# Clean-up of an attention plus expert-choice FFN kernel: renamed constants, an unused constant tile and two semaphores dropped, and the TensorE step schedule rewritten as plain branches

A Trainium2 kernel in raw Bass, reviewed for correctness before it was run.

## The reference

~~~python
import numpy as np
import jax
import jax.numpy as jnp
def _softmax(x, axis=-1):
    return jax.nn.softmax(x, axis=axis)
def _gelu(x):
    return jax.nn.gelu(x, approximate=True)
def _silu(x):
    return jax.nn.silu(x)
def _sigmoid(x):
    return jax.nn.sigmoid(x)
def _layernorm(x, axis=-1, eps=1e-05):
    m = jnp.mean(x, axis=axis, keepdims=True)
    v = jnp.var(x, axis=axis, keepdims=True)
    return (x - m) / jnp.sqrt(v + eps)
def _scatter_add(tgt, idx, src, axis=0):
    return tgt.at[idx].add(src)
def _segment_sum(src, seg, n):
    return jax.ops.segment_sum(src, seg, n)
kernel_name = 'mk_xattn_ffn_d1_seqx_r4_665f51'
def setup_inputs(seed: int=0):
    np.random.seed(seed)
    _w = jnp.asarray
    def _rec_inputs():
        import jax
        import jax.numpy as jnp
        _rk = jax.random.key(seed)
        x = -0.0003929 + 0.9999 * jax.random.normal(jax.random.fold_in(_rk, 1), (16, 256, 256), jnp.float32)
        _lenS = 256 - jax.random.randint(jax.random.fold_in(_rk, 7), (16,), 0, max(1, 256 // 4) + 1, jnp.int32)
        _lenS2 = 256 - jax.random.randint(jax.random.fold_in(_rk, 8), (16,), 0, max(1, 256 // 4) + 1, jnp.int32)
        _ctx_1024P = jax.random.normal(jax.random.fold_in(_rk, 11), (16, 16, 256), jnp.float32)
        _ctx_1024c = jax.random.dirichlet(jax.random.fold_in(_rk, 511), 0.3 * jnp.ones((16,), jnp.float32), (16, 256))
        _ctx_1024t = jnp.einsum('bsk,bkd->bsd', _ctx_1024c, _ctx_1024P)
        _ctx_1024t = _ctx_1024t * jax.lax.rsqrt(jnp.mean(jnp.square(_ctx_1024t)) + 1e-12) * 0.953939
        ctx_1024 = 2.81802e-05 + 1.00001 * (_ctx_1024t + 0.3 * jax.random.normal(jax.random.fold_in(_rk, 611), (16, 256, 256), jnp.float32))
        return (x, ctx_1024)
    x, ctx_1024 = _rec_inputs()
    def _L0_xattn_setup():
        import jax, jax.numpy as jnp
        import numpy as np
        key = jax.random.key(seed)
        ks = jax.random.split(key, 9)
        B, S, D = (8, 512, 256)
        Qd = Kd = Vd = 256
        s = 1.0 / np.sqrt(D)
        return {'query': jax.random.normal(ks[0], (B, S, D), jnp.float32), 'key': jax.random.normal(ks[1], (B, S, D), jnp.float32), 'value': jax.random.normal(ks[2], (B, S, D), jnp.float32), 'Wq': jax.random.normal(ks[3], (D, Qd), jnp.float32) * s, 'bq': jnp.zeros((Qd,), jnp.float32), 'Wk': jax.random.normal(ks[4], (D, Kd), jnp.float32) * s, 'bk': jnp.zeros((Kd,), jnp.float32), 'Wv': jax.random.normal(ks[5], (D, Vd), jnp.float32) * s, 'bv': jnp.zeros((Vd,), jnp.float32)}
    _L0_xattn_all = _L0_xattn_setup()
    _L0_xattn_in = {k: v for k, v in _L0_xattn_all.items() if k in ('Wq', 'bq', 'Wk', 'bk', 'Wv', 'bv')}
    del _L0_xattn_all
    def _L0_ffn_setup():
        import jax, jax.numpy as jnp
        import numpy as np
        B, L, H, E, FF, C = (4, 512, 256, 8, 1024, 2)
        key = jax.random.key(seed)
        ks = jax.random.split(key, 6)
        s = 0.02
        return {'x': jax.random.normal(ks[0], (B, L, H), dtype=jnp.float32), 'Wg': jax.random.normal(ks[1], (H, E), dtype=jnp.float32) * s, 'W1': jax.random.normal(ks[2], (E, H, FF), dtype=jnp.float32) * s, 'b1': jnp.zeros((E, FF), dtype=jnp.float32), 'W2': jax.random.normal(ks[3], (E, FF, H), dtype=jnp.float32) * s, 'b2': jnp.zeros((E, H), dtype=jnp.float32)}
    _L0_ffn_all = _L0_ffn_setup()
    _L0_ffn_in = {k: v for k, v in _L0_ffn_all.items() if k in ('Wg', 'W1', 'b1', 'W2', 'b2')}
    del _L0_ffn_all
    return {'x': x, 'ctx_1024': ctx_1024, 'L0_xattn_Wq': _L0_xattn_in['Wq'], 'L0_xattn_bq': _L0_xattn_in['bq'], 'L0_xattn_Wk': _L0_xattn_in['Wk'], 'L0_xattn_bk': _L0_xattn_in['bk'], 'L0_xattn_Wv': _L0_xattn_in['Wv'], 'L0_xattn_bv': _L0_xattn_in['bv'], 'L0_ffn_Wg': _L0_ffn_in['Wg'], 'L0_ffn_W1': _L0_ffn_in['W1'], 'L0_ffn_b1': _L0_ffn_in['b1'], 'L0_ffn_W2': _L0_ffn_in['W2'], 'L0_ffn_b2': _L0_ffn_in['b2']}
def reference(x, ctx_1024, L0_xattn_Wq, L0_xattn_bq, L0_xattn_Wk, L0_xattn_bk, L0_xattn_Wv, L0_xattn_bv, L0_ffn_Wg, L0_ffn_W1, L0_ffn_b1, L0_ffn_W2, L0_ffn_b2):
    import jax
    import jax.numpy as jnp
    def _L0_xattn_ref(query, key, value, Wq, bq, Wk, bk, Wv, bv):
        import jax, jax.numpy as jnp
        import numpy as np
        Q = jnp.einsum('bsd,de->bse', query, Wq) + bq
        K = jnp.einsum('bsd,de->bse', key, Wk) + bk
        V = jnp.einsum('bsd,de->bse', value, Wv) + bv
        scale = 1.0 / jnp.sqrt(jnp.asarray(K.shape[-1], Q.dtype))
        scores = jnp.einsum('bqe,bke->bqk', Q, K) * scale
        attn = jax.nn.softmax(scores, axis=-1)
        return jnp.einsum('bqk,bkv->bqv', attn, V)
    def _L0_ffn_ref(x, Wg, W1, b1, W2, b2):
        import jax, jax.numpy as jnp
        import numpy as np
        B, L, H, E, FF, C = (4, 512, 256, 8, 1024, 2)
        b, l, h = x.shape
        e = Wg.shape[1]
        n = b * l
        k = min(max(int(n * C / e), 1), n)
        xt = x.reshape(n, h)
        S = jax.nn.sigmoid(xt @ Wg).T
        G, I = jax.lax.top_k(S, k)
        ex = xt[I]
        hid = jax.nn.gelu(jnp.einsum('ekh,ehf->ekf', ex, W1) + b1[:, None, :], approximate=False)
        out = (jnp.einsum('ekf,efh->ekh', hid, W2) + b2[:, None, :]) * G[..., None]
        new_x = jnp.zeros_like(xt).at[I.reshape(-1)].add(out.reshape(-1, h))
        return new_x.reshape(b, l, h)
    x = x + _L0_xattn_ref(_layernorm(x, axis=-1), ctx_1024, ctx_1024, L0_xattn_Wq, L0_xattn_bq, L0_xattn_Wk, L0_xattn_bk, L0_xattn_Wv, L0_xattn_bv)
    x = x + _L0_ffn_ref(_layernorm(x, axis=-1), L0_ffn_Wg, L0_ffn_W1, L0_ffn_b1, L0_ffn_W2, L0_ffn_b2)
    return x
_drawn_inputs = setup_inputs
def setup_inputs(seed=0):
    import zlib
    import numpy as np
    out = dict(_drawn_inputs(seed))
    spreads = {'L0_xattn_bq': (0.0, 0.319),
     'L0_xattn_bk': (0.0, 0.8),
     'L0_xattn_bv': (0.0, 0.1),
     'L0_ffn_b1': (0.0, 0.286),
     'L0_ffn_b2': (0.0, 0.1)}
    factors = {}
    for name, (base, spread) in spreads.items():
        noise = np.random.default_rng([zlib.crc32(name.encode()), seed]).standard_normal(out[name].shape)
        drawn = base * np.exp(spread * noise) if base else spread * noise
        out[name] = jnp.asarray(drawn.astype(out[name].dtype))
    for name, factor in factors.items():
        out[name] = (out[name] * factor).astype(out[name].dtype)
    return out
~~~

## The kernel before

This version passed the check below.

Parts that the change does not touch are left out, as marked.

~~~python
import math
from contextlib import ExitStack
import numpy as np
import concourse.bass as bass
from concourse import mybir
F32 = mybir.dt.float32
F16 = mybir.dt.float16
BF16 = mybir.dt.bfloat16
I32 = mybir.dt.int32
ALU = mybir.AluOpType
ACT = mybir.ActivationFunctionType
AX = mybir.AxisListType
P = 128
def build(nc, x_d, ctx_d, wq_d, bq_d, wk_d, bk_d, wv_d, bv_d, wg_d, w1_d, b1_d, w2_d, b2_d, out_d):
    B, S, D = x_d.shape
    E, _, FF = w1_d.shape
    N = B * S
    K = max(N * 2 // E, 1)
    NT = N // P
    TP = 4
    NP = NT // TP
    PT_ = TP * P
    DC = D // P
    FC = FF // P
    KT = K // P
    SC = S // P
    EPS = 1e-5
    XS = 4.0
    AS = 16.0
    QS = XS * AS
    PS = 4096.0
    FS = 256.0
    SCORE = 1.0 / (QS * QS * math.sqrt(D))
    BITS = 30
    ROUNDS = BITS // 2
    UNROLL = 5
    HOTS = 4
    KEEP = 5
    SPLIT = 2
    NOWHERE = float(N)
    with ExitStack() as stack:
        def sb(name, shape, dt=F32):
            return stack.enter_context(nc.sbuf_tensor(name, shape, dt))
        def sem(name):
            return stack.enter_context(nc.semaphore(name))
        rows_d = nc.dram_tensor("rows_d", [N, D + E], F32).ap()
        ident = sb("ident", [P, P])
        ones16 = sb("ones16", [P, P], BF16)
        before16 = sb("before16", [P, P], BF16)
        same16 = sb("same16", [P, P], BF16)
        apart = sb("apart", [P, P], I32)
        onesf = sb("onesf", [P, P])
        pick = sb("pick", [P, E])
        order16 = sb("order16", [P, 4, P], BF16)
        iota16 = sb("iota16", [P, P, NT], BF16)
        iota8 = sb("iota8", [P, NT, KT])
        tileno = sb("tileno", [P, NT, KT])
# ... lines 58 to 70 left out
        b2_bc = sb("b2_bc", [P, E, D])
        xres = sb("xres", [P, NT, D])
        ctx = sb("ctx", [P, TP, D])
        xn = sb("xn", [P, TP, D])
        xn2 = sb("xn2", [P, TP, D])
        st1 = sb("st1", [P, TP, 6]); mv1 = sb("mv1", [P, TP, 2])
        rstd1 = sb("rstd1", [P, TP]); nmr1 = sb("nmr1", [P, TP])
        st2 = sb("st2", [P, TP, 6]); mv2 = sb("mv2", [P, TP, 2])
        rstd2 = sb("rstd2", [P, TP]); nmr2 = sb("nmr2", [P, TP])
        xT = [sb(f"xT{i}", [P, DC, PT_], F16) for i in "hl"]
        cT = [sb(f"cT{i}", [P, DC, PT_], F16) for i in "hl"]
        qT = [sb(f"qT{i}", [P, DC, PT_], F16) for i in "hl"]
        kT = [sb(f"kT{i}", [P, DC, PT_], F16) for i in "hl"]
        v = [sb(f"v{i}", [P, TP, D], F16) for i in "hl"]
        prob = sb("prob", [P, TP, S])
        pT = [sb(f"pT{i}", [P, SC, PT_], F16) for i in "hl"]
        nmax = sb("nmax", [P, TP]); nbias = sb("nbias", [P, TP])
        rsum = sb("rsum", [P, TP]); rinv = sb("rinv", [P, TP]); rinvs = sb("rinvs", [P, TP])
        xn2T = sb("xn2T", [P, DC, PT_])
        logit = sb("logit", [P, NT, E])
        gate = sb("gate", [P, NT, E])
        HT = NT // 2
        keyT = sb("keyT", [P, 2, P])
        junk = sb("junk", [P, 4, 2, P], BF16)
        steps = sb("steps", [P, 3], I32)
        trial = sb("trial", [P, 3], I32)
        cand = sb("cand", [P, 4])
        cnt = sb("cnt", [P, 3], BF16)
# ... lines 99 to 111 left out
        ids_s = sb("ids_s", [P, KT], I32)
        ex = sb("ex", [P, KT, D + E])
        ge = sb("ge", [P, KT])
        exT = [sb(f"exT{i}", [P, DC, K], F16) for i in "hl"]
        w1r = sb("w1r", [P, DC, FF]); w2r = sb("w2r", [P, FC, D])
        w1 = [sb(f"w1{i}", [P, DC, FF], F16) for i in "hl"]
        w2 = [sb(f"w2{i}", [P, FC, D], F16) for i in "hl"]
        b1e = sb("b1e", [P, FC])
        b2e = sb("b2e", [P, D])
        g32 = sb("g32", [P, 2, PT_])
        hid = [xres[:, i * NT // 2:(i + 1) * NT // 2, :].bitcast(F16).rearrange("p t d -> p (t d)")
               .rearrange("p (f k) -> p f k", f=FC) for i in range(2)]
        yt = sb("yt", [P, 2, D])
        yo = sb("yo", [P, KT, D])
        bank = [stack.enter_context(nc.psum_tensor(f"bank{i}", [P, 2, 512], F32)) for i in range(4)]
        A_, B_, C_, D_ = bank
        names = """ld_x0 ld_x1 ld_x2 ld_w ld_wg ld_b ld_bv ld_b2 ld_ctx const0 const1 const2 const3 and_s same_s
            w_hi_s w_lo_s b_tr b_col b_qk
            ln1_st ln1_mv ln1_eps ln1_rstd ln1_mr ln1_nmr xn_rdy xbv
            x_tr x_hi x_lo c_tr c_hi c_lo q_mm q_hi q_lo k_mm k_hi k_lo v_mm v_hi v_lo
            s_mm s_max s_nb s_exp s_ri s_ris p_tr p_hi p_lo o_mm o_ev
            ln2_st ln2_mv ln2_eps ln2_rstd ln2_mr ln2_nmr xn2_rdy st_x1 st_xn
            x2_tr x2_ev l_mm l_ev
            gate_r st_gate key_tr key_ev init_s srch_tr srch_cmp srch_mm srch_sel srch_base srch_step
            kq_s kq_mm above_s tot_s pref_mm pos_a pos_s split_i early_s
            lo_s hot_s hie_s hi_s val_s id_mm id_ev ids_s_ idss_s gat_a gat_b ge_s ex_tr ex_hi ex_lo
            ld_w1 ld_w2 w1_hi_s w1_lo_s w2_hi_s w2_lo_s b1e_s b2e_s
            h_mm h_g h_hi h_lo y_mm y_t y_o sc_done tick_g tick_s tick_a""".split()
        s = {n: sem(n) for n in names}
        block = stack.enter_context(nc.Block())
        MID0, MID1 = 3, NP - 3
        def phase_a(engine, body):
            for n in range(MID0):
                body(n, n)
            with engine.Fori(MID0, MID1 + 1) as n:
                body(n, None)
            for n in range(MID1 + 1, NP + 2):
                body(n, n)
        def runs(n, k, shift):
            return k is None or 0 <= k - shift < NP
        def half(a, h):
            return a[:, :, h * 2 * P:(h + 1) * 2 * P]
        def by_half(b, h):
            return b[:, h, :].rearrange("p (c k) -> p c k", c=2)
        def tiles(n):
            return bass.ds(n * TP, TP)
        @block.sync
        def _(sp):
# ... lines 160 to 165 left out
            for i, w_d in enumerate((wq_d, wk_d, wv_d)):
                sp.dma_start(w_raw[:, i], w_d.rearrange("(c p) e -> p c e", p=P)).then_inc(s["ld_w"], 16)
            sp.dma_start(brow[0:NB1, :], b1_d.rearrange("e (f p) -> (e f) p", p=P)).then_inc(s["ld_b"], 16)
            sp.dma_start(brow[NB1:NB1 + DC, :], bq_d.rearrange("(f p) -> f p", p=P)).then_inc(s["ld_b"], 16)
# ... lines 170 to 174 left out
            def body(n, k):
                if runs(n, k, -1):
                    sp.wait_ge(s["c_tr"], n + 1)
                    sp.dma_start(ctx[:, :, :], cv[:, tiles(n + 1), :]).then_inc(s["ld_ctx"], 16)
                if k == 0:
                    sp.dma_start(xres[:, 2 * TP:NT, :], xv[:, 2 * TP:NT, :]).then_inc(s["ld_x2"], 16)
                if k == 1:
                    for e in range(E):
                        sp.dma_start(b2_bc[:, e, :], b2_d[e, :].partition_broadcast(P)).then_inc(s["ld_b2"], 16)
                    sp.dma_start(w1r[:, :, :], w1_d[0].rearrange("(c p) f -> p c f", p=P)).then_inc(s["ld_w1"], 16)
                    sp.dma_start(w2r[:, :, :], w2_d[0].rearrange("(c p) f -> p c f", p=P)).then_inc(s["ld_w2"], 16)
                if runs(n, k, 2):
                    sp.wait_ge(s["xn2_rdy"], TP * (n - 1))
                    sp.dma_start(rv[:, tiles(n - 2), 0:D], xn2[:, :, :]).then_inc(s["st_xn"], 16)
                if runs(n, k, 1):
                    sp.wait_ge(s["o_ev"], TP * n)
                    sp.dma_start(ov[:, tiles(n - 1), :], xres[:, tiles(n - 1), :]).then_inc(s["st_x1"], 16)
            phase_a(sp, body)
            sp.wait_ge(s["gate_r"], 1)
            sp.dma_start(rv[:, :, D:D + E], gate[:, :, :]).then_inc(s["st_gate"], 16)
            with sp.Fori(1, E) as e:
                sp.wait_ge(s["w1_lo_s"], 4 * e)
                sp.dma_start(w1r[:, :, :], w1_d[bass.ds(e, 1)].rearrange("o (c p) f -> p (o c) f", p=P)).then_inc(s["ld_w1"], 16)
                sp.wait_ge(s["w2_lo_s"], 4 * e)
                sp.dma_start(w2r[:, :, :], w2_d[bass.ds(e, 1)].rearrange("o (c p) f -> p (o c) f", p=P)).then_inc(s["ld_w2"], 16)
            sp.wait_ge(s["sc_done"], 16 * KT * E)
            sp.wait_ge(s["st_x1"], 16 * NP)
            sp.wait_ge(s["st_xn"], 16 * NP)
            sp.wait_ge(s["st_gate"], 16)
        @block.gpsimd
        def _(pool):
# ... lines 206 to 209 left out
            pool.affine_select(out=ident[:], in_=ident[:], compare_op=ALU.not_equal, fill=1.0, base=0,
                               pattern=[[-1, P]], channel_multiplier=1).then_inc(s["const1"], 1)
            pool.affine_select(out=before16[:], in_=before16[:], compare_op=ALU.is_gt, fill=0.0, base=0,
                               pattern=[[1, P]], channel_multiplier=-1).then_inc(s["const1"], 1)
            pool.affine_select(out=pick[:], in_=pick[:], compare_op=ALU.not_equal, fill=1.0, base=0,
                               pattern=[[-1, E]], channel_multiplier=1).then_inc(s["const1"], 1)
            pool.memset(mhalf[:], -0.5).then_inc(s["const1"], 1)
            pool.memset(eps[:], EPS).then_inc(s["const1"], 1)
            pool.memset(minus[:], -1.0).then_inc(s["const1"], 1)
            pool.memset(ones16[:], 1.0).then_inc(s["const1"], 1)
            pool.memset(onesf[:], 1.0).then_inc(s["const1"], 1)
            def ln_scale(mv, rstd, nmr, a, c, tl):
                pool.tensor_tensor(rstd[:, tl], mv[:, tl, 1], eps[:, tl], ALU.add).then_inc(s[a + "_eps"], 1)
                pool.wait_ge(s[a + "_eps"], c + 1)
                pool.tensor_tensor(rstd[:, tl], rstd[:, tl], mhalf[:, tl], ALU.pow).then_inc(s[a + "_rstd"], 1)
                pool.wait_ge(s[a + "_rstd"], c + 1)
                pool.tensor_tensor(nmr[:, tl], mv[:, tl, 0], rstd[:, tl], ALU.mult).then_inc(s[a + "_mr"], 1)
                pool.wait_ge(s[a + "_mr"], c + 1)
                pool.tensor_tensor(nmr[:, tl], nmr[:, tl], minus[:, tl], ALU.mult).then_inc(s[a + "_nmr"], 1)
# ... lines 229 to 234 left out
            def add_bv(n):
                pool.wait_ge(s["xn_rdy"], TP * (n + 1))
                pool.tensor_tensor(xres[:, tiles(n), :], xres[:, tiles(n), :], bv_bc[:], ALU.add).then_inc(s["xbv"], 1)
            pool.wait_ge(s["const1"], 6)
            ln1(0, True)
            pool.wait_ge(s["ld_bv"], 16 * TP)
            add_bv(0)
            def body(n, k):
                if runs(n, k, -1):
                    ln1(n + 1)
                    add_bv(n + 1)
                if runs(n, k, 1):
                    for h in range(2):
                        pool.wait_ge(s["ln2_mv"], TP * (n - 1) + 2 * h + 2)
                        if k != 1 and h == 0:
                            pool.wait_ge(s["xn2_rdy"], TP * (n - 1))
                        ln_scale(mv2, rstd2, nmr2, "ln2", 2 * (n - 1) + h, slice(2 * h, 2 * h + 2))
                if k == 1:
                    pool.iota(apart[:], [[1, P]], base=P, channel_multiplier=-1).then_inc(s["const2"], 1)
                    pool.iota(iota8[:], [[0, NT], [1, KT]], base=0, channel_multiplier=0, allow_small_or_imprecise_dtypes=True).then_inc(s["const2"], 1)
                    pool.iota(tileno[:], [[1, NT], [0, KT]], base=0, channel_multiplier=0, allow_small_or_imprecise_dtypes=True).then_inc(s["const2"], 1)
                    pool.iota(partno[:], [[0, 1]], base=0, channel_multiplier=1, allow_small_or_imprecise_dtypes=True).then_inc(s["const2"], 1)
            phase_a(pool, body)
            pool.iota(iota16[:], [[1, P], [0, NT]], base=0, channel_multiplier=0, allow_small_or_imprecise_dtypes=True).then_inc(s["const3"], 1)
            rows_out = out_d.rearrange("b s d -> (b s) d")
            def gather(e, first):
                pool.wait_ge(s["ids_s_"], e + 1)
                if not first:
                    pool.wait_ge(s["ex_tr"], 4 * e)
                    pool.wait_ge(s["ge_s"], e)
                    pool.wait_ge(s["tick_g"], e)
                pool.tensor_tensor(pool_tick[:, 0:1], eps[:, 0:1], eps[:, 0:1], ALU.add).then_inc(s["tick_g"], 1)
                for t in range(KT):
                    pool.indirect_dma_start(out=ex[:, t, :], out_offset=None, in_=rows_d,
                                            in_offset=bass.IndirectOffsetOnAxis(ap=ids[:, t:t + 1], axis=0)
                                            ).then_inc(s["gat_a"] if t < KT // 2 else s["gat_b"], 16)
            def scatter(e, first):
                if not first:
                    pool.wait_ge(s["sc_done"], 16 * KT * e)
                for t in range(KT):
                    pool.wait_ge(s["y_o"], KT * e + t + 1)
                    if not first:
                        pool.wait_ge(s["tick_s"], KT * (e - 1) + t + 1)
                    pool.tensor_tensor(pool_tick[:, t + 1:t + 2], eps[:, 0:1], eps[:, 0:1], ALU.add).then_inc(s["tick_s"], 1)
                    pool.indirect_dma_start(out=rows_out, out_offset=bass.IndirectOffsetOnAxis(ap=ids_s[:, t:t + 1], axis=0),
                                            in_=yo[:, t, :], in_offset=None, compute_op=ALU.add).then_inc(s["sc_done"], 16)
            pool.wait_ge(s["st_xn"], 16 * NP)
            pool.wait_ge(s["st_gate"], 16)
            gather(0, True)
            pool.wait_ge(s["st_x1"], 16 * NP)
            gather(1, False)
            scatter(0, True)
# ... lines 287 to 291 left out
        def _(act):
            def hi(dst, src, mm, done, count, scale=1.0, bias=0.0, func=ACT.Identity):
                act.wait_ge(s[mm], count)
                act.activation(dst, src, func, bias=bias, scale=scale).then_inc(s[done], 1)
            def apply_ln(dst, rstd, nmr, a, n, done):
                for t in range(TP):
                    if t % 2 == 0:
                        act.wait_ge(s[a + "_nmr"], 2 * n + t // 2 + 1)
                    act.activation(dst[:, t, :], xres[:, bass.ds(n * TP + t, 1), :].rearrange("p o d -> p (o d)"), ACT.Identity,
                                   bias=nmr[:, t:t + 1], scale=rstd[:, t:t + 1]).then_inc(s[done], 1)
            def w1_hi(e, c):
                act.activation(w1[0][:, c], w1r[:, c], ACT.Copy, scale=FS).then_inc(s["w1_hi_s"], 1)
# ... lines 304 to 316 left out
            def body(n, k):
# ... lines 318 to 336 left out
                if runs(n, k, 0):
                    act.wait_ge(s["v_mm"], n + 1)
                    if k != 0:
                        act.wait_ge(s["o_mm"], TP * n)
                    act.activation(v[0][:], A_[:].rearrange("p a (b d) -> p (a b) d", d=D), ACT.Identity).then_inc(s["v_hi"], 1)
                if runs(n, k, 2):
                    for h in range(2):
                        act.wait_ge(s["x2_tr"], 2 * (n - 2) + h + 1)
                        if k != 2 and h == 0:
                            act.wait_ge(s["l_mm"], 2 * (n - 2))
                        act.activation(half(xn2T, h), by_half(C_, h), ACT.Copy).then_inc(s["x2_ev"], 1)
                if runs(n, k, -1):
                    hi(xT[0][:], D_[:], "x_tr", "x_hi", n + 2, scale=XS)
# ... lines 350 to 364 left out
            phase_a(act, body)
            act.wait_ge(s["l_ev"], NP)
            act.activation(gate[:], logit[:], ACT.Sigmoid).then_inc(s["gate_r"], 1)
            act.wait_ge(s["key_tr"], 1)
            act.activation(keyT[:], A_[:, 0, 0:2 * P].rearrange("p (a b) -> p a b", a=2), ACT.Sigmoid).then_inc(s["key_ev"], 1)
            def ex_hi(e, i):
                act.wait_ge(s["ex_tr"], 4 * e + i + 1)
                act.activation(exT[0][:, i % 2, (i // 2) * 512:(i // 2 + 1) * 512], D_[:, i % 2, :],
                               ACT.Copy, scale=XS).then_inc(s["ex_hi"], 1)
            def layer1(e, first):
                act.wait_ge(s["b1e_s"], e + 1)
                if first:
                    act.activation(act_tick[:], eps[:, 0:1], ACT.Gelu).then_inc(s["tick_a"], 1)
                for u in range(2 * FC):
                    h, f = u // FC, u % FC
                    if first and u == SPLIT:
                        ex_hi(0, 2)
                        ex_hi(0, 3)
                    act.wait_ge(s["h_mm"], 2 * FC * e + u + 1)
                    src = bank[(u % 4) // 2][:, u % 2, :]
                    if not (first and u < 2):
                        act.wait_ge(s["h_lo"], 2 * FC * e + u - 1)
                    act.activation(g32[:, u % 2, :], src, ACT.Gelu, bias=b1e[:, f:f + 1],
                                   scale=1.0 / (XS * FS)).then_inc(s["h_g"], 1)
                    if not first and f == 0:
                        act.wait_ge(s["y_mm"], KT * (e - 1) + (KT // 2) * (h + 1))
                    act.activation(hid[0][:, f, h * 512:(h + 1) * 512], src, ACT.Gelu, bias=b1e[:, f:f + 1],
                                   scale=1.0 / (XS * FS)).then_inc(s["h_hi"], 1)
            def layer2(e, first, last):
                act.wait_ge(s["ge_s"], e + 1)
                if not first:
                    act.wait_ge(s["sc_done"], 16 * KT * e)
                if not last:
                    act.wait_ge(s["ld_w1"], 16 * (e + 2))
                for t in range(KT):
                    if not last and t < DC:
                        w1_hi(e + 1, t)
                    act.wait_ge(s["y_t"], KT * e + t + 1)
                    act.activation(yo[:, t, :], yt[:, t % 2, :], ACT.Copy, scale=ge[:, t:t + 1]).then_inc(s["y_o"], 1)
                    if not last and t < 4:
                        ex_hi(e + 1, t)
            for i in range(2):
                ex_hi(0, i)
            act.wait_ge(s["st_x1"], 16 * NP)
            layer1(0, True)
            layer2(0, True, False)
# ... lines 411 to 416 left out
        def _(dve):
            def stats(n, st, mv, a, h):
# ... lines 419 to 423 left out
                for t in (2 * h, 2 * h + 1):
                    dve.bn_aggr(mv[:, t, :], st[:, t, :]).then_inc(s[a + "_mv"], 1)
            def lo(dst, src, hi_, ready, count, done, scale=None):
                dve.wait_ge(s[ready], count)
                if scale is None:
                    dve.tensor_tensor(dst, src, hi_, ALU.subtract).then_inc(s[done], 1)
                else:
                    dve.scalar_tensor_tensor(dst, src, scale, hi_, ALU.mult, ALU.subtract).then_inc(s[done], 1)
            def w1_lo(e, j):
                c, half = j // 2, slice((j % 2) * (FF // 2), (j % 2 + 1) * (FF // 2))
                dve.wait_ge(s["w1_hi_s"], DC * e + c + 1)
                dve.scalar_tensor_tensor(w1[1][:, c, half], w1r[:, c, half], FS, w1[0][:, c, half],
                                         ALU.mult, ALU.subtract).then_inc(s["w1_lo_s"], 1)
            def search_constants():
                dve.wait_ge(s["const2"], 4)
                dve.tensor_scalar(apart[:], apart[:], E - 1, None, ALU.bitwise_and).then_inc(s["and_s"], 1)
                dve.wait_ge(s["and_s"], 1)
                dve.tensor_scalar(same16[:], apart[:], 0.0, None, ALU.is_equal).then_inc(s["same_s"], 1)
                dve.wait_ge(s["same_s"], 1)
                dve.wait_ge(s["const1"], 8)
                dve.tensor_tensor(order16[:, 0], same16[:], before16[:], ALU.mult).then_inc(s["early_s"], 1)
                dve.tensor_copy(order16[:, 1:4], same16[:, :].unsqueeze(1).broadcast_to([P, 3, P])).then_inc(s["early_s"], 1)
                for c in range(3):
                    dve.memset(steps[:, c:c + 1], (c + 1) << (BITS - 2)).then_inc(s["init_s"], 1)
                    dve.memset(trial[:, c:c + 1], (c + 1) << (BITS - 2)).then_inc(s["init_s"], 1)
                dve.memset(cand[:, 3:4], 0.0).then_inc(s["init_s"], 1)
            dve.wait_ge(s["ld_x0"], 16)
            for h in range(2):
                stats(0, st1, mv1, "ln1", h)
            lo(w_lo[:].rearrange("p a b c -> p (a b c)"), w_raw[:].rearrange("p a b c -> p (a b c)"), w_hi[:].rearrange("p a b c -> p (a b c)"), "w_hi_s", 1, "w_lo_s", AS)
            lo(xT[1][:], D_[:], xT[0][:], "x_hi", 1, "x_lo", XS)
            dve.wait_ge(s["b_col"], 1)
            dve.tensor_scalar(bqk[:], bcol[:, NB1:], QS, None, ALU.mult).then_inc(s["b_qk"], 1)
            dve.wait_ge(s["b_qk"], 1)
            def x1_stats(n, k, h):
                if k != 1 and h == 0:
                    dve.wait_ge(s["ln2_nmr"], 2 * (n - 1))
                dve.wait_ge(s["o_ev"], TP * (n - 1) + 2 * h + 2)
                stats(n - 1, st2, mv2, "ln2", h)
            def body(n, k):
                if runs(n, k, 0):
                    lo(cT[1][:], C_[:], cT[0][:], "c_hi", n + 1, "c_lo", XS)
                if runs(n, k, -1):
                    dve.wait_ge(s["ln1_nmr"], 2 * (n + 1))
                    if k == 0 or k == 1:
                        dve.wait_ge(s[("ld_x1", "ld_x2")[k]], 16)
                    for h in range(2):
                        stats(n + 1, st1, mv1, "ln1", h)
                if runs(n, k, 0):
                    for c in range(DC):
                        dve.wait_ge(s["q_hi"], DC * n + c + 1)
                        dve.scalar_tensor_tensor(qT[1][:, c, :], A_[:, c, :], bqk[:, c:c + 1], qT[0][:, c, :], ALU.add, ALU.subtract).then_inc(s["q_lo"], 1)
                if runs(n, k, 1):
                    dve.wait_ge(s["s_exp"], TP * n)
                    dve.reciprocal(rinv[:], rsum[:]).then_inc(s["s_ri"], 1)
                    dve.wait_ge(s["s_ri"], n)
                    dve.tensor_scalar(rinvs[:], rinv[:], 1.0 / QS, None, ALU.mult).then_inc(s["s_ris"], 1)
                if runs(n, k, 0):
                    for c in range(DC):
                        dve.wait_ge(s["k_hi"], DC * n + c + 1)
                        dve.scalar_tensor_tensor(kT[1][:, c, :], D_[:, c, :], bqk[:, DC + c:DC + c + 1], kT[0][:, c, :], ALU.add, ALU.subtract).then_inc(s["k_lo"], 1)
                if runs(n, k, 1):
                    for h in range(2):
                        lo(half(pT[1], h), by_half(B_, h), half(pT[0], h), "p_hi", 2 * (n - 1) + h + 1, "p_lo")
                if runs(n, k, 1):
                    dve.wait_ge(s["xbv"], n)
                    dve.wait_ge(s["s_ris"], n)
                    for t in range(TP):
                        if t % 2 == 0:
                            dve.wait_ge(s["o_mm"], TP * (n - 1) + t + 2)
                        xt = xres[:, bass.ds((n - 1) * TP + t, 1), :].rearrange("p o d -> p (o d)")
                        dve.scalar_tensor_tensor(xt, B_[:, t // 2, (t % 2) * D:(t % 2 + 1) * D], rinvs[:, t:t + 1], xt,
                                                 ALU.mult, ALU.add).then_inc(s["o_ev"], 1)
                        if k == NP and t % 2 == 1:
                            x1_stats(n, k, t // 2)
                if runs(n, k, 0):
                    lo(v[1][:], A_[:].rearrange("p a (b d) -> p (a b) d", d=D), v[0][:], "v_hi", n + 1, "v_lo")
                if runs(n, k, -1):
                    lo(xT[1][:], D_[:], xT[0][:], "x_hi", n + 2, "x_lo", XS)
                if runs(n, k, 2) and k not in (NP - 1, NP):
                    dve.wait_ge(s["l_mm"], 2 * (n - 1))
                    dve.tensor_copy(logit[:, tiles(n - 2), :].rearrange("p (h t) e -> p h (t e)", h=2), C_[:, :, 0:2 * E]).then_inc(s["l_ev"], 1)
                if runs(n, k, 1) and k != NP:
                    for h in range(2):
                        x1_stats(n, k, h)
                if runs(n, k, 2) and k == NP:
                    dve.wait_ge(s["l_mm"], 2 * (n - 1))
                    dve.tensor_copy(logit[:, tiles(n - 2), :].rearrange("p (h t) e -> p h (t e)", h=2), C_[:, :, 0:2 * E]).then_inc(s["l_ev"], 1)
                if k == NP:
                    for j in range(4):
                        w1_lo(0, j)
                    search_constants()
                if runs(n, k, 0):
                    for h in range(2):
                        tl = slice(2 * h, 2 * h + 2)
                        dve.wait_ge(s["s_mm"], 2 * n + h + 1)
                        dve.tensor_reduce(nmax[:, tl], B_[:, h, :].rearrange("p (b k) -> p b k", k=S), AX.X, ALU.max, negate=True).then_inc(s["s_max"], 1)
                        if k != 0 and h == 0:
                            dve.wait_ge(s["s_exp"], TP * n)
                        dve.wait_ge(s["s_max"], 2 * n + h + 1)
                        dve.tensor_scalar(nbias[:, tl], nmax[:, tl], SCORE, math.log(PS), ALU.mult, ALU.add).then_inc(s["s_nb"], 1)
                if runs(n, k, 2) and k == NP - 1:
                    dve.wait_ge(s["l_mm"], 2 * (n - 1))
                    dve.tensor_copy(logit[:, tiles(n - 2), :].rearrange("p (h t) e -> p h (t e)", h=2), C_[:, :, 0:2 * E]).then_inc(s["l_ev"], 1)
            phase_a(dve, body)
            dve.wait_ge(s["init_s"], 7)
            dve.wait_ge(s["key_ev"], 1)
            with dve.Fori(0, ROUNDS // UNROLL) as i:
                for j in range(UNROLL):
                    r = i * UNROLL + j
                    dve.wait_ge(s["srch_tr"], r)
                    for c in range(3):
                        dve.tensor_scalar(junk[:, c], keyT[:], trial[:, c:c + 1].bitcast(F32), None, ALU.is_ge, ALU.add,
                                          accum_out=cnt[:, c:c + 1]).then_inc(s["srch_cmp"], 1)
                    dve.tensor_scalar(steps[:], steps[:], 2, None, ALU.logical_shift_right).then_inc(s["srch_step"], 1)
                    dve.wait_ge(s["srch_step"], r + 1)
                    dve.wait_ge(s["srch_mm"], r + 1)
                    dve.scalar_tensor_tensor(cand[:, 0:3], A_[:, 1, 0:3], float(K), trial[:].bitcast(F32), ALU.is_ge, ALU.mult).then_inc(s["srch_sel"], 1)
                    dve.wait_ge(s["srch_sel"], r + 1)
                    dve.tensor_reduce(cand[:, 3:4], cand[:], AX.X, ALU.max).then_inc(s["srch_base"], 1)
                    dve.wait_ge(s["srch_base"], r + 1)
                    dve.tensor_tensor(trial[:], steps[:], cand[:, 3:4].bitcast(I32).broadcast_to([P, 3]), ALU.bitwise_or).then_inc(s["srch_tr"], 1)
            dve.tensor_scalar(kth_q[:], pick[:], cand[:, 3:4], None, ALU.mult).then_inc(s["kq_s"], 1)
            for a, op in enumerate((ALU.is_gt, ALU.is_equal)):
                for h in range(2):
# ... lines 549 to 556 left out
            dve.scalar_tensor_tensor(place[:].rearrange("p a t e -> p (a t e)"), B_[:, 0, :], NOWHERE,
                                     above[:].rearrange("p a t e -> p (a t e)"), ALU.subtract, ALU.mult).then_inc(s["pos_a"], 1)
            dve.wait_ge(s["pos_a"], 1)
            dve.scalar_tensor_tensor(pos[:].rearrange("p t e -> p (t e)"), place[:, 0].rearrange("p t e -> p (t e)"), NOWHERE,
                                     place[:, 1].rearrange("p t e -> p (t e)"), ALU.add, ALU.add).then_inc(s["pos_s"], 1)
            dve.wait_ge(s["pos_s"], 1)
            dve.tensor_scalar(loi[:], pos[:], P - 1, None, ALU.bitwise_and).then_inc(s["split_i"], 1)
            dve.tensor_scalar(hii[:], pos[:], int(math.log2(P)), None, ALU.logical_shift_right).then_inc(s["split_i"], 1)
            dve.wait_ge(s["split_i"], 2)
            def places(e, first):
# ... lines 567 to 673 left out
        def _(pe):
# ... lines 675 to 700 left out
            NR = NB1 + 2 * DC
# ... lines 702 to 726 left out
            def attend(n, k):
                pe.wait_ge(s["v_lo"], n)
                for t in range(TP):
                    if t % 2 == 0:
                        pe.wait_ge(s["p_lo"], 2 * (n - 1) + t // 2 + 1)
                    pairs(B_[:, t // 2, (t % 2) * D:(t % 2 + 1) * D], lambda a, c: pT[a][:, c, t * P:(t + 1) * P],
                          lambda b, c: v[b][:, (t // SC) * SC + c, :], SC).then_inc(s["o_mm"], 1)
            def transpose_x1(n, k):
                if k is not None and k >= NP:
                    pe.wait_ge(s["l_ev"], n - 2)
                for h in range(2):
                    pe.wait_ge(s["xn2_rdy"], TP * (n - 2) + 2 * h + 2)
                    half_T(C_, xn2, h).then_inc(s["x2_tr"], 1)
            def transpose_x(n, k):
                pe.wait_ge(s["k_lo"], DC * (n + 1))
                x_transposes(n + 1)
            def router(n, k):
                if k == 2:
                    pe.wait_ge(s["ld_wg"], 16)
                for t in range(TP):
# ... lines 747 to 751 left out
                    if t % 2 == 1:
                        last.then_inc(s["l_mm"], 1)
            def score(n, k):
                pe.wait_ge(s["q_lo"], DC * (n + 1))
                pe.wait_ge(s["k_lo"], DC * (n + 1))
                for t in range(TP):
                    if k != 0 and t % 2 == 0:
                        pe.wait_ge(s["o_ev"], TP * (n - 1) + t + 2)
                    b0 = (t // SC) * S
                    last = pairs(B_[:, t // 2, (t % 2) * S:(t % 2 + 1) * S], lambda a, e: qT[a][:, e, t * P:(t + 1) * P],
                                 lambda b, e: kT[b][:, e, b0:b0 + S], DC)
                    if t % 2 == 1:
                        last.then_inc(s["s_mm"], 1)
            def transpose_ctx(n, k):
                pe.wait_ge(s["ld_ctx"], 16 * (n + 2))
                if k is None or k >= 2:
                    pe.wait_ge(s["l_ev"], n - 1)
                transposes(C_, ctx, 0, TP).then_inc(s["c_tr"], 1)
            STEPS = ((project_qk, 0), (transpose_p, 1), (project_v, 0), (attend, 1), (transpose_x1, 2), (transpose_x, -1),
                     (router, 2), (score, 0), (transpose_ctx, -1))
            LAST = ((project_qk, 0), (transpose_p, 1), (project_v, 0), (attend, 1), (transpose_x1, 2), (score, 0), (router, 2))
            AFTER = ((transpose_p, 1), (attend, 1), (transpose_x1, 2), (router, 2))
            def body(n, k):
                for step, shift in LAST if k == NP - 1 else AFTER if k is not None and k >= NP else STEPS:
                    if runs(n, k, shift):
                        step(n, k)
            phase_a(pe, body)
            pe.wait_ge(s["l_ev"], NP)
            for h in range(2):
                last = pe.transpose(A_[:, 0, h * P:(h + 1) * P], logit[:, h * HT:(h + 1) * HT, :].rearrange("p t e -> p (t e)"), ident[:])
            last.then_inc(s["key_tr"], 1)
            pe.wait_ge(s["same_s"], 1)
            with pe.Fori(0, ROUNDS // UNROLL) as i:
                for j in range(UNROLL):
                    r = i * UNROLL + j
                    pe.wait_ge(s["srch_cmp"], 3 * (r + 1))
                    pe.matmul(A_[:, 1, 0:3], same16[:], cnt[:], start=True, stop=True).then_inc(s["srch_mm"], 1)
            pe.wait_ge(s["kq_s"], 1)
            pe.wait_ge(s["key_ev"], 1)
            pe.matmul(A_[:, 0, 0:E], onesf[:], kth_q[:], start=True, stop=True).then_inc(s["kq_mm"], 1)
            pe.wait_ge(s["tot_s"], 4)
            pe.wait_ge(s["early_s"], 2)
# ... lines 794 to 797 left out
            pe.wait_ge(s["above_s"], 2)
            pe.matmul(B_[:, 0, :], before16[:], above[:].rearrange("p a t e -> p (a t e)"), start=False, stop=True).then_inc(s["pref_mm"], 1)
            def list_of(e, first, to=D_):
                pe.wait_ge(s["val_s"], 2 * (e + 1))
                if not first:
# ... lines 803 to 808 left out
            def rows_T(e, i):
                pe.wait_ge(s["gat_a"] if i < 2 else s["gat_b"], 8 * KT * (e + 1))
                if i >= 2:
                    pe.wait_ge(s["ex_lo"], 4 * e + i - 1)
# ... lines 813 to 854 left out
INS = ["x", "ctx_1024", "L0_xattn_Wq", "L0_xattn_bq", "L0_xattn_Wk", "L0_xattn_bk", "L0_xattn_Wv", "L0_xattn_bv",
       "L0_ffn_Wg", "L0_ffn_W1", "L0_ffn_b1", "L0_ffn_W2", "L0_ffn_b2"]
def kernel(**inputs):
# ... lines 858 to 861 left out
    for name in INS:
        a = np.ascontiguousarray(inputs[name])
        arrays[f"in_{name}"] = a
        args.append(nc.dram_tensor(f"in_{name}", a.shape, mybir.dt.from_np(a.dtype), kind="ExternalInput").ap())
    out = nc.dram_tensor("out", inputs["x"].shape, F32, kind="ExternalOutput").ap()
# ... lines 867 to 870 left out
~~~

## The change

The revision tidies the raw-engine kernel without meaning to change its arithmetic or schedule. It removes the `ones16` tile and the `h_g` and `tick_a` semaphores as unused, and lowers the matching `const1` wait. `PT_` becomes `PAIR`, and a shadowing local `half` becomes `cols`. The TensorE tables `STEPS`, `LAST` and `AFTER` become one `body` of conditional calls, and long lines are wrapped.

~~~diff
--- before.py
+++ after.py
@@ -18,9 +18,9 @@
     K = max(N * 2 // E, 1)
     NT = N // P
     TP = 4
     NP = NT // TP
-    PT_ = TP * P
+    PAIR = TP * P
     DC = D // P
     FC = FF // P
     KT = K // P
     SC = S // P
@@ -44,9 +44,8 @@
         def sem(name):
             return stack.enter_context(nc.semaphore(name))
         rows_d = nc.dram_tensor("rows_d", [N, D + E], F32).ap()
         ident = sb("ident", [P, P])
-        ones16 = sb("ones16", [P, P], BF16)
         before16 = sb("before16", [P, P], BF16)
         same16 = sb("same16", [P, P], BF16)
         apart = sb("apart", [P, P], I32)
         onesf = sb("onesf", [P, P])
@@ -76,18 +75,18 @@
         st1 = sb("st1", [P, TP, 6]); mv1 = sb("mv1", [P, TP, 2])
         rstd1 = sb("rstd1", [P, TP]); nmr1 = sb("nmr1", [P, TP])
         st2 = sb("st2", [P, TP, 6]); mv2 = sb("mv2", [P, TP, 2])
         rstd2 = sb("rstd2", [P, TP]); nmr2 = sb("nmr2", [P, TP])
-        xT = [sb(f"xT{i}", [P, DC, PT_], F16) for i in "hl"]
-        cT = [sb(f"cT{i}", [P, DC, PT_], F16) for i in "hl"]
-        qT = [sb(f"qT{i}", [P, DC, PT_], F16) for i in "hl"]
-        kT = [sb(f"kT{i}", [P, DC, PT_], F16) for i in "hl"]
+        xT = [sb(f"xT{i}", [P, DC, PAIR], F16) for i in "hl"]
+        cT = [sb(f"cT{i}", [P, DC, PAIR], F16) for i in "hl"]
+        qT = [sb(f"qT{i}", [P, DC, PAIR], F16) for i in "hl"]
+        kT = [sb(f"kT{i}", [P, DC, PAIR], F16) for i in "hl"]
         v = [sb(f"v{i}", [P, TP, D], F16) for i in "hl"]
         prob = sb("prob", [P, TP, S])
-        pT = [sb(f"pT{i}", [P, SC, PT_], F16) for i in "hl"]
+        pT = [sb(f"pT{i}", [P, SC, PAIR], F16) for i in "hl"]
         nmax = sb("nmax", [P, TP]); nbias = sb("nbias", [P, TP])
         rsum = sb("rsum", [P, TP]); rinv = sb("rinv", [P, TP]); rinvs = sb("rinvs", [P, TP])
-        xn2T = sb("xn2T", [P, DC, PT_])
+        xn2T = sb("xn2T", [P, DC, PAIR])
         logit = sb("logit", [P, NT, E])
         gate = sb("gate", [P, NT, E])
         HT = NT // 2
         keyT = sb("keyT", [P, 2, P])
@@ -117,9 +116,9 @@
         w1 = [sb(f"w1{i}", [P, DC, FF], F16) for i in "hl"]
         w2 = [sb(f"w2{i}", [P, FC, D], F16) for i in "hl"]
         b1e = sb("b1e", [P, FC])
         b2e = sb("b2e", [P, D])
-        g32 = sb("g32", [P, 2, PT_])
+        g32 = sb("g32", [P, 2, PAIR])
         hid = [xres[:, i * NT // 2:(i + 1) * NT // 2, :].bitcast(F16).rearrange("p t d -> p (t d)")
                .rearrange("p (f k) -> p f k", f=FC) for i in range(2)]
         yt = sb("yt", [P, 2, D])
         yo = sb("yo", [P, KT, D])
@@ -135,9 +134,9 @@
             gate_r st_gate key_tr key_ev init_s srch_tr srch_cmp srch_mm srch_sel srch_base srch_step
             kq_s kq_mm above_s tot_s pref_mm pos_a pos_s split_i early_s
             lo_s hot_s hie_s hi_s val_s id_mm id_ev ids_s_ idss_s gat_a gat_b ge_s ex_tr ex_hi ex_lo
             ld_w1 ld_w2 w1_hi_s w1_lo_s w2_hi_s w2_lo_s b1e_s b2e_s
-            h_mm h_g h_hi h_lo y_mm y_t y_o sc_done tick_g tick_s tick_a""".split()
+            h_mm h_hi h_lo y_mm y_t y_o sc_done tick_g tick_s""".split()
         s = {n: sem(n) for n in names}
         block = stack.enter_context(nc.Block())
         MID0, MID1 = 3, NP - 3
         def phase_a(engine, body):
@@ -215,9 +214,8 @@
                                pattern=[[-1, E]], channel_multiplier=1).then_inc(s["const1"], 1)
             pool.memset(mhalf[:], -0.5).then_inc(s["const1"], 1)
             pool.memset(eps[:], EPS).then_inc(s["const1"], 1)
             pool.memset(minus[:], -1.0).then_inc(s["const1"], 1)
-            pool.memset(ones16[:], 1.0).then_inc(s["const1"], 1)
             pool.memset(onesf[:], 1.0).then_inc(s["const1"], 1)
             def ln_scale(mv, rstd, nmr, a, c, tl):
                 pool.tensor_tensor(rstd[:, tl], mv[:, tl, 1], eps[:, tl], ALU.add).then_inc(s[a + "_eps"], 1)
                 pool.wait_ge(s[a + "_eps"], c + 1)
@@ -250,13 +248,17 @@
                             pool.wait_ge(s["xn2_rdy"], TP * (n - 1))
                         ln_scale(mv2, rstd2, nmr2, "ln2", 2 * (n - 1) + h, slice(2 * h, 2 * h + 2))
                 if k == 1:
                     pool.iota(apart[:], [[1, P]], base=P, channel_multiplier=-1).then_inc(s["const2"], 1)
-                    pool.iota(iota8[:], [[0, NT], [1, KT]], base=0, channel_multiplier=0, allow_small_or_imprecise_dtypes=True).then_inc(s["const2"], 1)
-                    pool.iota(tileno[:], [[1, NT], [0, KT]], base=0, channel_multiplier=0, allow_small_or_imprecise_dtypes=True).then_inc(s["const2"], 1)
-                    pool.iota(partno[:], [[0, 1]], base=0, channel_multiplier=1, allow_small_or_imprecise_dtypes=True).then_inc(s["const2"], 1)
+                    pool.iota(iota8[:], [[0, NT], [1, KT]], base=0, channel_multiplier=0,
+                              allow_small_or_imprecise_dtypes=True).then_inc(s["const2"], 1)
+                    pool.iota(tileno[:], [[1, NT], [0, KT]], base=0, channel_multiplier=0,
+                              allow_small_or_imprecise_dtypes=True).then_inc(s["const2"], 1)
+                    pool.iota(partno[:], [[0, 1]], base=0, channel_multiplier=1,
+                              allow_small_or_imprecise_dtypes=True).then_inc(s["const2"], 1)
             phase_a(pool, body)
-            pool.iota(iota16[:], [[1, P], [0, NT]], base=0, channel_multiplier=0, allow_small_or_imprecise_dtypes=True).then_inc(s["const3"], 1)
+            pool.iota(iota16[:], [[1, P], [0, NT]], base=0, channel_multiplier=0,
+                      allow_small_or_imprecise_dtypes=True).then_inc(s["const3"], 1)
             rows_out = out_d.rearrange("b s d -> (b s) d")
             def gather(e, first):
                 pool.wait_ge(s["ids_s_"], e + 1)
                 if not first:
@@ -373,9 +375,9 @@
                                ACT.Copy, scale=XS).then_inc(s["ex_hi"], 1)
             def layer1(e, first):
                 act.wait_ge(s["b1e_s"], e + 1)
                 if first:
-                    act.activation(act_tick[:], eps[:, 0:1], ACT.Gelu).then_inc(s["tick_a"], 1)
+                    act.activation(act_tick[:], eps[:, 0:1], ACT.Gelu)
                 for u in range(2 * FC):
                     h, f = u // FC, u % FC
                     if first and u == SPLIT:
                         ex_hi(0, 2)
@@ -384,9 +386,9 @@
                     src = bank[(u % 4) // 2][:, u % 2, :]
                     if not (first and u < 2):
                         act.wait_ge(s["h_lo"], 2 * FC * e + u - 1)
                     act.activation(g32[:, u % 2, :], src, ACT.Gelu, bias=b1e[:, f:f + 1],
-                                   scale=1.0 / (XS * FS)).then_inc(s["h_g"], 1)
+                                   scale=1.0 / (XS * FS))
                     if not first and f == 0:
                         act.wait_ge(s["y_mm"], KT * (e - 1) + (KT // 2) * (h + 1))
                     act.activation(hid[0][:, f, h * 512:(h + 1) * 512], src, ACT.Gelu, bias=b1e[:, f:f + 1],
                                    scale=1.0 / (XS * FS)).then_inc(s["h_hi"], 1)
@@ -429,19 +431,19 @@
                     dve.tensor_tensor(dst, src, hi_, ALU.subtract).then_inc(s[done], 1)
                 else:
                     dve.scalar_tensor_tensor(dst, src, scale, hi_, ALU.mult, ALU.subtract).then_inc(s[done], 1)
             def w1_lo(e, j):
-                c, half = j // 2, slice((j % 2) * (FF // 2), (j % 2 + 1) * (FF // 2))
+                c, cols = j // 2, slice((j % 2) * (FF // 2), (j % 2 + 1) * (FF // 2))
                 dve.wait_ge(s["w1_hi_s"], DC * e + c + 1)
-                dve.scalar_tensor_tensor(w1[1][:, c, half], w1r[:, c, half], FS, w1[0][:, c, half],
+                dve.scalar_tensor_tensor(w1[1][:, c, cols], w1r[:, c, cols], FS, w1[0][:, c, cols],
                                          ALU.mult, ALU.subtract).then_inc(s["w1_lo_s"], 1)
             def search_constants():
                 dve.wait_ge(s["const2"], 4)
                 dve.tensor_scalar(apart[:], apart[:], E - 1, None, ALU.bitwise_and).then_inc(s["and_s"], 1)
                 dve.wait_ge(s["and_s"], 1)
                 dve.tensor_scalar(same16[:], apart[:], 0.0, None, ALU.is_equal).then_inc(s["same_s"], 1)
                 dve.wait_ge(s["same_s"], 1)
-                dve.wait_ge(s["const1"], 8)
+                dve.wait_ge(s["const1"], 7)
                 dve.tensor_tensor(order16[:, 0], same16[:], before16[:], ALU.mult).then_inc(s["early_s"], 1)
                 dve.tensor_copy(order16[:, 1:4], same16[:, :].unsqueeze(1).broadcast_to([P, 3, P])).then_inc(s["early_s"], 1)
                 for c in range(3):
                     dve.memset(steps[:, c:c + 1], (c + 1) << (BITS - 2)).then_inc(s["init_s"], 1)
@@ -449,9 +451,9 @@
                 dve.memset(cand[:, 3:4], 0.0).then_inc(s["init_s"], 1)
             dve.wait_ge(s["ld_x0"], 16)
             for h in range(2):
                 stats(0, st1, mv1, "ln1", h)
-            lo(w_lo[:].rearrange("p a b c -> p (a b c)"), w_raw[:].rearrange("p a b c -> p (a b c)"), w_hi[:].rearrange("p a b c -> p (a b c)"), "w_hi_s", 1, "w_lo_s", AS)
+            lo(*(w[:].rearrange("p a b c -> p (a b c)") for w in (w_lo, w_raw, w_hi)), "w_hi_s", 1, "w_lo_s", AS)
             lo(xT[1][:], D_[:], xT[0][:], "x_hi", 1, "x_lo", XS)
             dve.wait_ge(s["b_col"], 1)
             dve.tensor_scalar(bqk[:], bcol[:, NB1:], QS, None, ALU.mult).then_inc(s["b_qk"], 1)
             dve.wait_ge(s["b_qk"], 1)
@@ -471,18 +473,20 @@
                         stats(n + 1, st1, mv1, "ln1", h)
                 if runs(n, k, 0):
                     for c in range(DC):
                         dve.wait_ge(s["q_hi"], DC * n + c + 1)
-                        dve.scalar_tensor_tensor(qT[1][:, c, :], A_[:, c, :], bqk[:, c:c + 1], qT[0][:, c, :], ALU.add, ALU.subtract).then_inc(s["q_lo"], 1)
+                        dve.scalar_tensor_tensor(qT[1][:, c, :], A_[:, c, :], bqk[:, c:c + 1], qT[0][:, c, :],
+                                                 ALU.add, ALU.subtract).then_inc(s["q_lo"], 1)
                 if runs(n, k, 1):
                     dve.wait_ge(s["s_exp"], TP * n)
                     dve.reciprocal(rinv[:], rsum[:]).then_inc(s["s_ri"], 1)
                     dve.wait_ge(s["s_ri"], n)
                     dve.tensor_scalar(rinvs[:], rinv[:], 1.0 / QS, None, ALU.mult).then_inc(s["s_ris"], 1)
                 if runs(n, k, 0):
                     for c in range(DC):
                         dve.wait_ge(s["k_hi"], DC * n + c + 1)
-                        dve.scalar_tensor_tensor(kT[1][:, c, :], D_[:, c, :], bqk[:, DC + c:DC + c + 1], kT[0][:, c, :], ALU.add, ALU.subtract).then_inc(s["k_lo"], 1)
+                        dve.scalar_tensor_tensor(kT[1][:, c, :], D_[:, c, :], bqk[:, DC + c:DC + c + 1], kT[0][:, c, :],
+                                                 ALU.add, ALU.subtract).then_inc(s["k_lo"], 1)
                 if runs(n, k, 1):
                     for h in range(2):
                         lo(half(pT[1], h), by_half(B_, h), half(pT[0], h), "p_hi", 2 * (n - 1) + h + 1, "p_lo")
                 if runs(n, k, 1):
@@ -501,15 +505,17 @@
                 if runs(n, k, -1):
                     lo(xT[1][:], D_[:], xT[0][:], "x_hi", n + 2, "x_lo", XS)
                 if runs(n, k, 2) and k not in (NP - 1, NP):
                     dve.wait_ge(s["l_mm"], 2 * (n - 1))
-                    dve.tensor_copy(logit[:, tiles(n - 2), :].rearrange("p (h t) e -> p h (t e)", h=2), C_[:, :, 0:2 * E]).then_inc(s["l_ev"], 1)
+                    dve.tensor_copy(logit[:, tiles(n - 2), :].rearrange("p (h t) e -> p h (t e)", h=2),
+                                    C_[:, :, 0:2 * E]).then_inc(s["l_ev"], 1)
                 if runs(n, k, 1) and k != NP:
                     for h in range(2):
                         x1_stats(n, k, h)
                 if runs(n, k, 2) and k == NP:
                     dve.wait_ge(s["l_mm"], 2 * (n - 1))
-                    dve.tensor_copy(logit[:, tiles(n - 2), :].rearrange("p (h t) e -> p h (t e)", h=2), C_[:, :, 0:2 * E]).then_inc(s["l_ev"], 1)
+                    dve.tensor_copy(logit[:, tiles(n - 2), :].rearrange("p (h t) e -> p h (t e)", h=2),
+                                    C_[:, :, 0:2 * E]).then_inc(s["l_ev"], 1)
                 if k == NP:
                     for j in range(4):
                         w1_lo(0, j)
                     search_constants()
@@ -523,9 +529,10 @@
                         dve.wait_ge(s["s_max"], 2 * n + h + 1)
                         dve.tensor_scalar(nbias[:, tl], nmax[:, tl], SCORE, math.log(PS), ALU.mult, ALU.add).then_inc(s["s_nb"], 1)
                 if runs(n, k, 2) and k == NP - 1:
                     dve.wait_ge(s["l_mm"], 2 * (n - 1))
-                    dve.tensor_copy(logit[:, tiles(n - 2), :].rearrange("p (h t) e -> p h (t e)", h=2), C_[:, :, 0:2 * E]).then_inc(s["l_ev"], 1)
+                    dve.tensor_copy(logit[:, tiles(n - 2), :].rearrange("p (h t) e -> p h (t e)", h=2),
+                                    C_[:, :, 0:2 * E]).then_inc(s["l_ev"], 1)
             phase_a(dve, body)
             dve.wait_ge(s["init_s"], 7)
             dve.wait_ge(s["key_ev"], 1)
             with dve.Fori(0, ROUNDS // UNROLL) as i:
@@ -766,16 +773,29 @@
                 pe.wait_ge(s["ld_ctx"], 16 * (n + 2))
                 if k is None or k >= 2:
                     pe.wait_ge(s["l_ev"], n - 1)
                 transposes(C_, ctx, 0, TP).then_inc(s["c_tr"], 1)
-            STEPS = ((project_qk, 0), (transpose_p, 1), (project_v, 0), (attend, 1), (transpose_x1, 2), (transpose_x, -1),
-                     (router, 2), (score, 0), (transpose_ctx, -1))
-            LAST = ((project_qk, 0), (transpose_p, 1), (project_v, 0), (attend, 1), (transpose_x1, 2), (score, 0), (router, 2))
-            AFTER = ((transpose_p, 1), (attend, 1), (transpose_x1, 2), (router, 2))
             def body(n, k):
-                for step, shift in LAST if k == NP - 1 else AFTER if k is not None and k >= NP else STEPS:
-                    if runs(n, k, shift):
-                        step(n, k)
+                if runs(n, k, 0):
+                    project_qk(n, k)
+                if runs(n, k, 1):
+                    transpose_p(n, k)
+                if runs(n, k, 0):
+                    project_v(n, k)
+                if runs(n, k, 1):
+                    attend(n, k)
+                if runs(n, k, 2):
+                    transpose_x1(n, k)
+                if runs(n, k, -1):
+                    transpose_x(n, k)
+                if runs(n, k, 2) and k != NP - 1:
+                    router(n, k)
+                if runs(n, k, 0):
+                    score(n, k)
+                if k == NP - 1:
+                    router(n, k)
+                if runs(n, k, -1):
+                    transpose_ctx(n, k)
             phase_a(pe, body)
             pe.wait_ge(s["l_ev"], NP)
             for h in range(2):
                 last = pe.transpose(A_[:, 0, h * P:(h + 1) * P], logit[:, h * HT:(h + 1) * HT, :].rearrange("p t e -> p (t e)"), ident[:])
~~~

## The check

The check is the build for the chip, then a run in the instruction-level simulator with its race detector on. The run must end, and the outputs must be finite and agree with the reference within bounds. The ways it can end:

A. it passes
B. a data race: two accesses to the same memory (SBUF, PSUM or DRAM) that nothing orders, a PSUM bank conflict among them
C. a semaphore race: a wait that different increments can meet, or an increment or clear that is not ordered with a wait and can change what the wait sees
D. deadlock or hang: instructions wait on each other for ever, whether the build finds the cycle, the simulator stops, or the run times out
E. NaN or inf turns up in an output or on the way
F. wrong values: finite, but they differ from the reference by more than the check allows
G. a read of memory that was never written or still holds another tile's data, or an access out of bounds
H. the build refuses the kernel: no space, an operand or instruction that the hardware rules do not allow, or a check of the builder such as low-precision accumulation
I. the chip stops the program with an error

## The review, before the run

**TensorE step order.** Here N = 4096, NT = 32 and NP = 8. `phase_a` therefore unrolls k = 0..2, loops n = 3..5 with `k=None`, and unrolls k = 6..9.
- k = None: `k != NP - 1` is true and `k == NP - 1` is false. `router` runs once, before `score`, and `transpose_ctx` is last, as in `STEPS`.
- k = 0..2 and 6: the same sequence, with `runs` dropping the same steps.
- k = 7: `runs(n, k, -1)` is 8 < 8, false, so both -1 steps drop out. The first `router` is skipped and the second follows `score`, which is `LAST`. The unguarded second call is legal because 7 - 2 = 5 lies in range.
- k = 8: `transpose_p`, `attend`, `transpose_x1`, `router`. k = 9: `transpose_x1`, `router`. Both match `AFTER`.

The counts on `l_mm`, `s_mm`, `c_tr` and `x2_tr` are therefore unchanged. So are the VectorE special cases at NP - 1 and NP that depend on this order.

**`const1`.** GpSimd now increments seven times: `ident`, `before16`, `pick`, `mhalf`, `eps`, `minus`, `onesf`. `dve.wait_ge(s["const1"], 7)` covers them all. `pool.wait_ge(s["const1"], 6)` still ends at `minus`, because the removed memset was the seventh of eight. PE's use of `onesf` follows `kq_s`, which VectorE raises after passing the wait for 7, so that read stays ordered. A wait for 8 in an unseen part would hang; none is visible.

**`h_g`.** This place deserves the least trust. The `g32` activation now raises nothing. The next ScalarE instruction writes `hid[0]` and raises `h_hi`. The VectorE subtraction is not shown, but the helper `lo` takes a single ready semaphore, and the natural one is `h_hi`.

The old version incremented `h_g`, and no visible line waits for it. An increment that nobody waits for orders nothing. The passing version must therefore already have relied on the later `h_hi` to cover the earlier `g32` write and its PSUM read. The Trainium skill's PSUM page says ScalarE's queue is strict FIFO and that updates attached to engine instructions fire on completion, which supports this.

Reuse of `g32[:, u % 2]` still waits for `h_lo >= 2*FC*e + u - 1`. That value means the subtraction for u - 2 is done, across experts as well. If hidden code did index `s["h_g"]`, the build would stop with a KeyError.

**`tick_a`.** The dummy Gelu writes `act_tick`, which no visible code reads, and no visible code waits for `tick_a`. Its source `eps` is already ordered through `ln1_nmr`, which GpSimd raises only after its own `const1` wait. Instructions without an increment already exist: the first of the two `key_tr` transposes has none.

**Names.** All visible uses of `PT_` are replaced, and `PAIR` has the same value, 512. `ones16` has no visible use. The prefix counts use `before16`, and the search uses `same16`. A leftover name in an omitted part would stop the build, but the edit pattern looks like a search for unused names.

**The starred call.** `lo(*(... for w in (w_lo, w_raw, w_hi)), "w_hi_s", 1, "w_lo_s", AS)` binds dst, src and hi in the original order. The remaining four arguments keep their positions.

**`w1_lo`.** `cols` holds the same slice as the old local `half`. Four calls per expert still match `w1_lo_s` at `4 * e`.

**Memory.** Dropping a 256-byte-per-partition tile frees space. Neither shapes nor dtypes change, and no initialisation of a live tile is lost.

**Numerics.** Scales, operand splits, the threshold search and the scatter order are identical. The `iota` and `tensor_copy` edits, and the `scalar_tensor_tensor` edits outside `w1_lo`, are line breaks only.

Chances: A 0.92, B 0.02, C 0.01, D 0.01, E 0.003, F 0.007, G 0.005, H 0.02, I 0.005.

Forecast: A.

## The result

The version passed the check.

## Which parts matter

Each of these was run through the same check:

- the change without its part at lines 475 to 505 (from `dve.scalar_tensor_tensor(qT[1][:, c, :], A_[:, c, :], bqk[:, c:c + 1],`) of the kernel before: passed the check
- the change without its part at lines 511 to 777 (from `dve.tensor_copy(logit[:, tiles(n - 2), :].rearrange("p (h t) e -> p h `) of the kernel before: passed the check

## Why

Three edits could have changed what the machine does: the TensorE schedule, the `const1` count, and the two dropped semaphores. The rest of the visible change is the dropped `ones16` tile, names, line wrapping and the starred call, which binds the same operands in the same order.

**The schedule.** With NP = 8, `if runs(n, k, 2) and k != NP - 1` and `if k == NP - 1` together call `router` once on every trip from k = 2 on, and not at k = 0 and 1.
- In the runtime loop `k` is None, so the first test holds and the second does not.
- At k = 7 only the second test holds. It places `router` after `score`, as `LAST` did.
- At k = 8 and 9 the `runs` guards leave the steps of `AFTER`.

The `l_mm` count is therefore still two per group. The run that left out lines 511 to 777 kept the tables with most of the other edits, and it passed. The full change with the branches passed too, so both forms hold in the simulator.

A small slip here would be losing `k != NP - 1`. `router` would then run twice at k = 7 and raise `l_mm` to 14 instead of 12. At n = 8 VectorE waits `dve.wait_ge(s["l_mm"], 2 * (n - 1))`, which is 14. That would be met early, and `C_` could be copied out while TensorE was still putting transposes into it. Not run.

**`const1`.** Seven increments remain: `ident`, `before16`, `pick`, `mhalf`, `eps`, `minus` and `onesf`. `dve.wait_ge(s["const1"], 7)` asks for exactly that number. The removed memset stood after `minus`, so `pool.wait_ge(s["const1"], 6)` still covers the same six.

Had the 8 stayed, GpSimd would have finished its memsets at 7, and VectorE would have stopped in `search_constants`, at k = 8, ahead of its last `l_ev` increment, which comes at k = 9. TensorE would then wait for ever, at the latest at `pe.wait_ge(s["l_ev"], NP)`. Not run.

**`h_g` and `tick_a`.** Every semaphore in the printed code is looked up in `s = {n: sem(n) for n in names}`. A wait on a dropped name would raise a KeyError at build time. The version built, so no code that the build executes uses either name, the unprinted lines included. In the same way, no executed line still needs `ones16` or `PT_`.

An increment that nobody waits for orders nothing. The order of the `g32` write before its VectorE reader must come from something later, and the visible candidate is `h_hi` on the next ScalarE instruction. Reuse of a `g32` half is held by `act.wait_ge(s["h_lo"], 2 * FC * e + u - 1)`, which is unchanged: that count is reached once the subtraction for u - 2 has ended.

The dummy Gelu writes `act_tick`, which no visible line reads, so losing its increment takes away no visible ordering.

**The run without lines 475 to 505.** That part holds only wrapped calls, two `scalar_tensor_tensor` and one `tensor_copy`. The pass says only that they are not needed.

**What is not settled.** The VectorE subtraction that reads `g32` is in a part left out, so its wait on `h_hi` is inferred. No run left out the `const1` edit or the dropped semaphores alone. Nothing printed measures speed, so whether the edit changes time is not run.

## On a chip

Nothing shown ran on a chip. The change visibly leaves the cross-engine orderings as they were, but `g32` appears to be covered by the increment of the following ScalarE instruction; the Trainium skill's PSUM page says that ScalarE's queue is strict FIFO and that engine-attached updates fire on completion, which supports this without measuring that pair.

## The review in hindsight

The review forecast A, and the version passed. Two steps decided it. One counted the seven remaining `const1` increments against the wait lowered to 7. The other worked `body` through k = 0..2 and 6..9 and through `k=None`, and found `router` called at most once per trip, in the same position as in the tables.

On `h_g` the argument was sound: "An increment that nobody waits for orders nothing." The review also saw that a leftover index would be "a KeyError", which the build has since closed for the left-out lines.

The one thin spot is "the natural one is `h_hi`". It was marked as a guess about code not shown, and the pass fits it without proving it.

## What to carry to other kernels

When a clean-up removes an instruction that raises a shared semaphore, recount the increments and compare every wait on that name, including the partial ones. When a semaphore is dropped, look for its waiters: with none, no ordering goes with it, and a name-to-semaphore dictionary makes a leftover use that the build executes fail there. When a step table becomes branches, evaluate each guard for every unrolled trip and for the runtime-loop case, and check that each step runs as often as before and in the old place.
